# First version of a one-core graph layer plus routed feed-forward kernel: split-float32r adjacency product, on-chip expert placement, record scatter, pipelined expert units, all hand-synchronised

A Trainium2 kernel in raw Bass, reviewed for correctness before it was run.

## The reference

~~~python
import numpy as np
import jax
import jax.numpy as jnp
def _softmax(x, axis=-1):
    return jax.nn.softmax(x, axis=axis)
def _gelu(x):
    return jax.nn.gelu(x, approximate=True)
def _silu(x):
    return jax.nn.silu(x)
def _sigmoid(x):
    return jax.nn.sigmoid(x)
def _layernorm(x, axis=-1, eps=1e-05):
    m = jnp.mean(x, axis=axis, keepdims=True)
    v = jnp.var(x, axis=axis, keepdims=True)
    return (x - m) / jnp.sqrt(v + eps)
def _scatter_add(tgt, idx, src, axis=0):
    return tgt.at[idx].add(src)
def _segment_sum(src, seg, n):
    return jax.ops.segment_sum(src, seg, n)
kernel_name = 'mk_adj_ffn_d1_adj_r2_4bbfc5'
def setup_inputs(seed: int=0):
    np.random.seed(seed)
    _w = jnp.asarray
    def _rec_inputs():
        import jax
        import jax.numpy as jnp
        _gk = jax.random.key(seed)
        x = -8.776e-05 + 1 * jax.random.normal(jax.random.fold_in(_gk, 1), (10000, 128), jnp.float32)
        _a = jax.random.bernoulli(jax.random.fold_in(_gk, 2), 0.0016, (10000, 10000))
        _a = jnp.logical_or(_a, jnp.eye(10000, dtype=bool))
        _af = _a.astype(jnp.float32)
        _af = _af * jax.random.uniform(jax.random.fold_in(_gk, 3), (10000, 10000), jnp.float32, 0.05, 1)
        adj = _af
        return (x, adj)
    x, adj = _rec_inputs()
    def _L0_gnn_setup():
        import jax, jax.numpy as jnp
        import numpy as np
        N_USER = 10000
        N_ITEM = 10000
        HID = 128
        key = jax.random.key(seed)
        k1, k2, k3, k4, k5, k6, k7 = jax.random.split(key, 7)
        scale = 1.0 / np.sqrt(HID)
        return {'user_feat': jax.random.normal(k1, (N_USER, HID), dtype=jnp.float32), 'item_feat': jax.random.normal(k2, (N_ITEM, HID), dtype=jnp.float32), 'adj': jax.random.uniform(k3, (N_USER, N_ITEM), dtype=jnp.float32), 'W_item': jax.random.uniform(k4, (HID, HID), dtype=jnp.float32, minval=-scale, maxval=scale), 'b_item': jax.random.uniform(k5, (HID,), dtype=jnp.float32, minval=-scale, maxval=scale), 'W_user': jax.random.uniform(k6, (HID, HID), dtype=jnp.float32, minval=-scale, maxval=scale), 'b_user': jax.random.uniform(k7, (HID,), dtype=jnp.float32, minval=-scale, maxval=scale)}
    _L0_gnn_all = _L0_gnn_setup()
    _L0_gnn_in = {k: v for k, v in _L0_gnn_all.items() if k in ('item_feat', 'W_item', 'b_item', 'W_user', 'b_user')}
    del _L0_gnn_all
    def _L0_ffn_setup():
        import math
        import jax, jax.numpy as jnp
        import numpy as np
        CAPACITY_FACTOR = 1.25
        key = jax.random.key(seed)
        ks = jax.random.split(key, 5)
        B, L, D, F, E = (8, 4096, 128, 512, 8)
        h = jax.random.normal(ks[0], (B, L, D), dtype=jnp.float32)
        gate_w = jax.random.normal(ks[1], (D, E), dtype=jnp.float32) * 0.02
        gate_b = jnp.zeros((E,), dtype=jnp.float32)
        w1 = jax.random.normal(ks[2], (E, D, F), dtype=jnp.float32) * (1.0 / math.sqrt(D))
        b1 = jnp.zeros((E, F), dtype=jnp.float32)
        w2 = jax.random.normal(ks[3], (E, F, D), dtype=jnp.float32) * (1.0 / math.sqrt(F))
        b2 = jnp.zeros((E, D), dtype=jnp.float32)
        return {'h': h, 'gate_w': gate_w, 'gate_b': gate_b, 'w1': w1, 'b1': b1, 'w2': w2, 'b2': b2}
    _L0_ffn_all = _L0_ffn_setup()
    _L0_ffn_in = {k: v for k, v in _L0_ffn_all.items() if k in ('gate_w', 'gate_b', 'w1', 'b1', 'w2', 'b2')}
    del _L0_ffn_all
    return {'x': x, 'adj': adj, 'L0_gnn_item_feat': _L0_gnn_in['item_feat'], 'L0_gnn_W_item': _L0_gnn_in['W_item'], 'L0_gnn_b_item': _L0_gnn_in['b_item'], 'L0_gnn_W_user': _L0_gnn_in['W_user'], 'L0_gnn_b_user': _L0_gnn_in['b_user'], 'L0_ffn_gate_w': _L0_ffn_in['gate_w'], 'L0_ffn_gate_b': _L0_ffn_in['gate_b'], 'L0_ffn_w1': _L0_ffn_in['w1'], 'L0_ffn_b1': _L0_ffn_in['b1'], 'L0_ffn_w2': _L0_ffn_in['w2'], 'L0_ffn_b2': _L0_ffn_in['b2']}
def reference(x, adj, L0_gnn_item_feat, L0_gnn_W_item, L0_gnn_b_item, L0_gnn_W_user, L0_gnn_b_user, L0_ffn_gate_w, L0_ffn_gate_b, L0_ffn_w1, L0_ffn_b1, L0_ffn_w2, L0_ffn_b2):
    import jax
    import jax.numpy as jnp
    def _L0_gnn_ref(user_feat, item_feat, adj, W_item, b_item, W_user, b_user):
        import jax, jax.numpy as jnp
        import numpy as np
        N_USER = 10000
        N_ITEM = 10000
        HID = 128
        h = item_feat @ W_item.T + b_item
        b = user_feat @ W_user.T + b_user
        return jax.nn.relu(adj @ h + b)
    def _L0_ffn_ref(h, gate_w, gate_b, w1, b1, w2, b2):
        import math
        import jax, jax.numpy as jnp
        import numpy as np
        CAPACITY_FACTOR = 1.25
        B, L, D = h.shape
        E = gate_w.shape[1]
        T = B * L
        C = max(1, math.ceil(CAPACITY_FACTOR * T / E))
        x = h.reshape(T, D)
        logits = x @ gate_w + gate_b
        probs = jax.nn.softmax(logits, axis=-1)
        idx = jnp.argmax(probs, axis=-1)
        prb = jnp.take_along_axis(probs, idx[:, None], axis=1)[:, 0]
        one_hot = jax.nn.one_hot(idx, E, dtype=jnp.float32)
        pos = (jnp.cumsum(one_hot, axis=0) * one_hot).sum(-1).astype(jnp.int32) - 1
        kept = pos < C
        pos_safe = jnp.where(kept, pos, C)
        buf = jnp.zeros((E, C, D), dtype=h.dtype).at[idx, pos_safe].set(x, mode='drop')
        hmid = jax.nn.relu(jnp.einsum('ecd,edf->ecf', buf, w1) + b1[:, None, :])
        ybuf = jnp.einsum('ecf,efd->ecd', hmid, w2) + b2[:, None, :]
        pos_g = jnp.minimum(pos, C - 1)
        y_tok = ybuf[idx, pos_g] * (prb * kept)[:, None]
        y = y_tok.reshape(B, L, D)
        y = jnp.nan_to_num(y, nan=0.0, posinf=10000.0, neginf=-10000.0)
        return y
    x = x + _L0_gnn_ref(_layernorm(x, axis=-1), L0_gnn_item_feat, adj, L0_gnn_W_item, L0_gnn_b_item, L0_gnn_W_user, L0_gnn_b_user)
    x = x + _L0_ffn_ref(_layernorm(x, axis=-1)[None], L0_ffn_gate_w, L0_ffn_gate_b, L0_ffn_w1, L0_ffn_b1, L0_ffn_w2, L0_ffn_b2)[0]
    return x
_drawn_inputs = setup_inputs
def setup_inputs(seed=0):
    import zlib
    import numpy as np
    out = dict(_drawn_inputs(seed))
    spreads = {'L0_ffn_gate_b': (0.0, 0.1), 'L0_ffn_b1': (0.0, 0.8), 'L0_ffn_b2': (0.0, 0.797)}
    factors = {}
    for name, (base, spread) in spreads.items():
        noise = np.random.default_rng([zlib.crc32(name.encode()), seed]).standard_normal(out[name].shape)
        drawn = base * np.exp(spread * noise) if base else spread * noise
        out[name] = jnp.asarray(drawn.astype(out[name].dtype))
    for name, factor in factors.items():
        out[name] = (out[name] * factor).astype(out[name].dtype)
    return out
~~~

## The kernel

A first version; none has passed the check yet.

The kernel streams the dense adjacency in 20 blocks of 500 users. It splits each operand into a high and a low float32r part so that three fast matmuls approach fp32 accuracy, and it overlaps normalisation, gating and slot assignment of the previous block with the current product. Each kept token is scattered as a 132-word record into its expert's slots in DRAM. A software pipeline then runs 32 units of 392 slots through the experts and scatters the finished rows into the output. Dropped tokens keep the row stored by the first phase.

~~~python
from contextlib import ExitStack
import concourse.bass as bass
from concourse import mybir
ALU = mybir.AluOpType
ACT = mybir.ActivationFunctionType
AX = mybir.AxisListType
F32 = mybir.dt.float32
F32R = mybir.dt.float32r
U32 = mybir.dt.uint32
HID = 128
USERS = 10000
ITEMS = 10000
TILES = 4
TP = 125
BLOCK = TILES * TP
BLOCKS = USERS // BLOCK
FULL = ITEMS // 128
REM = ITEMS - FULL * 128
CHUNKS = FULL + 1
SIZES = [7, 6, 7, 6, 7, 6, 7, 6, 7, 6, 7, 7]
GROUPS = len(SIZES)
FIRST = [sum(SIZES[:g]) for g in range(GROUPS)]
GMAX = max(SIZES)
RAW = 3
SPLIT = 2
PER_RAW = GROUPS // RAW
HALF = GROUPS // 2
assert sum(SIZES) == CHUNKS and BLOCKS * BLOCK == USERS
EXPERTS = 8
FF = 512
FC = FF // 128
CAP = -(-5 * USERS // (4 * EXPERTS))
SLOT_P = 98
UNIT = 4 * SLOT_P
UNITS_E = -(-CAP // UNIT)
SLOTS_E = UNITS_E * UNIT
SLOTS = EXPERTS * SLOTS_E
UNITS = EXPERTS * UNITS_E
BODY = 2 * UNITS_E
REC = 132
C_GATE, C_RSTD, C_NB, C_TOK = 128, 129, 130, 131
NO_TOKEN = 16384
DROPPED = 1.0e6
EPS = 1e-5
CLIP = 1.0e4
W2 = FC * HID + FC + 1
COLS = {}
_at = 0
for _name, _n in (("ident", 128), ("tri", TP), ("rev", TILES * EXPERTS), ("tok", TILES), ("w_item", HID),
                  ("w_user", HID), ("b_item", HID), ("gate_w", EXPERTS), ("gate_b", TILES * EXPERTS),
                  ("b_user", 1)):
    COLS[_name] = (_at, _at + _n)
    _at += _n
NCONST = _at
def build(nc, adj_m, adj_r, items_t, x, consts, w1, w2, rec_d, out):
    ctx = ExitStack()
    with ctx:
        def sb(name, shape, dt=F32):
            return ctx.enter_context(nc.sbuf_tensor(name, shape, dt))
        def sem(name):
            return ctx.enter_context(nc.semaphore(name))
        cst = sb("cst", [128, NCONST])
        def const(name, rows=128):
            a, b = COLS[name]
            return cst[0:rows, a:b]
        ident = const("ident")
        h_hi = sb("h_hi", [128, CHUNKS * HID], F32R)
        h_lo = sb("h_lo", [128, CHUNKS * HID], F32R)
        raw = sb("raw", [128, RAW, GMAX * BLOCK])
        a_hi = sb("a_hi", [128, SPLIT, GMAX * BLOCK], F32R)
        a_lo = sb("a_lo", [128, SPLIT, GMAX * BLOCK], F32R)
        early = sb("early", [128, 3 * GMAX * HID])
        items = early[:, 0:2 * GMAX * HID].rearrange("p (r n) -> p r n", r=2)
        h_raw = early[:, 2 * GMAX * HID:3 * GMAX * HID]
        xb = sb("xb", [TP, TILES, HID])
        xl = sb("xl", [TP, TILES, HID])
        xlT = sb("xlT", [128, BLOCK])
        sum_a = sb("sum_a", [128, BLOCK])
        gnn = sb("gnn", [128, BLOCK])
        rec = sb("rec", [TP, TILES, REC])
        x2 = sb("x2", [TP, TILES, HID])
        x2T = sb("x2T", [128, BLOCK])
        zeros = sb("zeros", [128, 2 * REC])
        ones = sb("ones", [TP, TP])
        counts = sb("counts", [TP, EXPERTS])
        neghalf = sb("neghalf", [TP, TILES])
        quarters = sb("quarters", [TP, TILES])
        st = sb("st", [TP, TILES, 6])
        xst = sb("xst", [TP, TILES, 6])
        xw = sb("xw", [TP, TILES, 6])
        xrs = sb("xrs", [TP, TILES])
        xnb = sb("xnb", [TP, TILES])
        carrier_dve = sb("carrier_dve", [1, 1])
        w = sb("w", [TP, TILES, 6])
        carrier_pool = sb("carrier_pool", [TP, 1])
        lg = sb("lg", [TP, TILES, EXPERTS])
        lgm = sb("lgm", [TP, TILES, EXPERTS])
        mx = sb("mx", [TP, TILES])
        ex = sb("ex", [TP, TILES, EXPERTS])
        exs = sb("exs", [TP, TILES])
        wmask = sb("wmask", [TP, TILES, EXPERTS])
        best = sb("best", [TP, TILES])
        oh = sb("oh", [TP, TILES, EXPERTS])
        run = sb("run", [TP, TILES, EXPERTS])
        place = sb("place", [TP, TILES, EXPERTS])
        placed = sb("placed", [TP, TILES, EXPERTS])
        pos1 = sb("pos1", [TP, TILES])
        drop = sb("drop", [TP, TILES])
        slotf = sb("slotf", [TP, TILES])
        slot = sb("slot", [TP, TILES], U32)
        tok = sb("tok", [TP, TILES])
        wb1 = early[:, 0:2 * FF].rearrange("p (r n) -> p r n", r=2)
        wb2 = early[:, 2 * FF:2 * FF + 2 * W2].rearrange("p (r n) -> p r n", r=2)
        tail_at = [0]
        rawf = raw[:, :, :].rearrange("p r n -> p (r n)")
        def tail(rows, ring, *shape):
            n = 1
            for s in shape:
                n *= s
            a = tail_at[0]
            tail_at[0] += ring * n
            assert tail_at[0] <= RAW * GMAX * BLOCK
            v = rawf[0:rows, a:a + ring * n]
            if len(shape) == 1:
                return v.rearrange("p (r a) -> p r a", r=ring)
            return v.rearrange("p (r a b) -> p r a b", r=ring, a=shape[0])
        hm = tail(128, 2, FC, UNIT)
        recq = tail(SLOT_P, 4, 4, REC)
        x2q = tail(SLOT_P, 2, 4, HID)
        x2qT = tail(128, 2, UNIT)
        yT = tail(128, 2, UNIT)
        y = tail(SLOT_P, 2, 4, HID)
        ypos = tail(SLOT_P, 1, 4 * HID)
        yneg = xl[0:SLOT_P, :, :].rearrange("p j d -> p (j d)").unsqueeze(1)
        ymask = x2[0:SLOT_P, :, :].rearrange("p j d -> p (j d)").unsqueeze(1)
        yout = tail(SLOT_P, 2, 4, HID)
        toki = sb("toki", [SLOT_P, 4, 4], U32)
        bank = [ctx.enter_context(nc.psum_tensor(f"bank{i}", [128, 512], F32)) for i in range(8)]
        acc_a, acc_b, ps_gnn, ps_x, ps_g, ps_h0, ps_h1 = bank[:7]
        ps_logit = ps_g[0:TP, 0:TILES * EXPERTS].rearrange("p (j e) -> p j e", j=TILES)
        ps_count = bank[7][0:TP, 0:EXPERTS]
        ps_h = [ps_h0, ps_h1]
        ps_mid, ps_in, ps_y, ps_out = bank[0:4], bank[4], bank[5], bank[6]
        consts_loaded = sem("consts_loaded")
        zeros_set = sem("zeros_set")
        rec_cleared = sem("rec_cleared")
        set_up = sem("set_up")
        items_loaded = [sem(f"items_loaded{i}") for i in range(2)]
        h_product = sem("h_product")
        h_biased = sem("h_biased")
        h_hi_ready = sem("h_hi_ready")
        h_lo_ready = sem("h_lo_ready")
        raw_loaded = [sem(f"raw_loaded{i}") for i in range(RAW)]
        hi_ready = sem("hi_ready")
        lo_ready = sem("lo_ready")
        multiplied = sem("multiplied")
        x_loaded = sem("x_loaded")
        x_stats = sem("x_stats")
        x_norm = sem("x_norm")
        xl_ready = sem("xl_ready")
        xl_turned = sem("xl_turned")
        xlT_ready = sem("xlT_ready")
        a_taken = sem("a_taken")
        gnn_ready = sem("gnn_ready")
        gnn_turned = sem("gnn_turned")
        x1_ready = sem("x1_ready")
        x1_stored = sem("x1_stored")
        stats_ready = sem("stats_ready")
        norm_ready = sem("norm_ready")
        x2_ready = sem("x2_ready")
        x2_turned = sem("x2_turned")
        x2T_ready = sem("x2T_ready")
        logits_done = sem("logits_done")
        shifted = sem("shifted")
        exp_done = sem("exp_done")
        run_ready = sem("run_ready")
        count_done = sem("count_done")
        slots_ready = sem("slots_ready")
        scattered = sem("scattered")
        dve_chain = sem("dve_chain")
        pool_x_chain = sem("pool_x_chain")
        pool_x1_chain = sem("pool_x1_chain")
        weights_loaded = [sem(f"weights_loaded{i}") for i in range(2)]
        recq_loaded = [sem(f"recq_loaded{i}") for i in range(4)]
        x2q_ready = sem("x2q_ready")
        x2q_turned = sem("x2q_turned")
        x2qT_ready = sem("x2qT_ready")
        mid_done = sem("mid_done")
        hm_ready = sem("hm_ready")
        y_done = sem("y_done")
        yT_ready = sem("yT_ready")
        y_turned = sem("y_turned")
        y_ready = sem("y_ready")
        yout_ready = sem("yout_ready")
        y_gated = sem("y_gated")
        y_parts = sem("y_parts")
        toki_ready = sem("toki_ready")
        sent = [sem(f"sent{i}") for i in range(2)]
        class Chain:
            def __init__(self, eng, s, per):
                self.eng, self.s, self.per, self.n, self.base = eng, s, per, 0, 0
            def round(self, r):
                assert self.n in (0, self.per), (self.n, self.per)
                self.n, self.base = 0, r * self.per
            def did(self, ins):
                ins.then_inc(self.s, 1)
                self.n += 1
            def link(self, ins):
                self.did(ins)
                self.eng.wait_ge(self.s, self.base + self.n)
        def blocks(eng, body):
            body(0)
            with eng.Fori(1, BLOCKS) as b:
                body(b)
        def steps(eng, step):
            for k in range(BODY):
                step(0, k, k)
            with eng.Fori(1, UNITS // BODY) as i:
                for k in range(BODY):
                    step(i, k, None)
            for s in range(UNITS, UNITS + 3):
                step(s // BODY, s % BODY, s)
        def has(at, lag):
            return at is None or 0 <= at - lag < UNITS
        def group_cols(g):
            return SIZES[g] * BLOCK
        def loads(b, g):
            extra = 1 if g % RAW == (GROUPS - 1) % RAW else 0
            return (b * (PER_RAW + extra) + g // RAW + 1 + (1 if g == GROUPS - 1 else 0)) * 16
        def wait_on_dve(dve, s, n):
            dve.wait_ge(s, n)
            nc.vector.memset(carrier_dve[:, :], 0.0)
        def wait_on_pool(pool, s, n):
            pool.wait_ge(s, n)
            nc.gpsimd.tensor_tensor(carrier_pool[:, :], ones[:, 0:1], ones[:, 0:1], ALU.add)
        block = ctx.enter_context(nc.Block())
        @block.sync
        def _(sp):
            x_rows = x.rearrange("(r j) d -> r (j d)", j=TILES)
            out_rows = out.rearrange("(r j) d -> r (j d)", j=TILES)
            parts = ((0, 112), (112, TP))
            def load_items(g):
                if g >= 2:
                    sp.wait_ge(h_product, g - 1)
                a = FIRST[g] * 128
                b = min(a + SIZES[g] * 128, ITEMS)
                sp.dma_start(items[:, g % 2, 0:b - a], items_t[:, a:b]).then_inc(items_loaded[g % 2], 16)
            def load_x(b):
                for lo, hi in parts:
                    sp.dma_start(xb[lo:hi, :, :].rearrange("p j d -> p (j d)"),
                                 x_rows[bass.ds(b * TP + lo, hi - lo), :]).then_inc(x_loaded, 16)
            def body(b):
                first = isinstance(b, int)
                for g in range(GROUPS):
                    if first:
                        load_items(g)
                    if not first or g >= RAW:
                        sp.wait_ge(lo_ready, b * GROUPS + g - RAW + 1)
                    last = g == GROUPS - 1
                    n = (SIZES[g] - last) * BLOCK
                    a = FIRST[g] * BLOCK
                    adj_b = adj_m[b] if first else adj_m[bass.ds(b, 1), :, :].rearrange("o p n -> (o p) n")
                    sp.dma_start(raw[:, g % RAW, 0:n], adj_b[:, a:a + n],
                                 max_dma_last_dim=16384).then_inc(raw_loaded[g % RAW], 16)
                    if last:
                        rem_b = adj_r[b] if first else adj_r[bass.ds(b, 1), :, :].rearrange("o p n -> (o p) n")
                        sp.dma_start(raw[0:REM, g % RAW, n:n + BLOCK], rem_b).then_inc(raw_loaded[g % RAW], 16)
                    if first and g == 3:
                        load_x(b)
                    if not first and g == 6:
                        sp.wait_ge(x1_ready, b)
                        load_x(b)
                        for lo, hi in parts:
                            sp.dma_start(out_rows[bass.ds((b - 1) * TP + lo, hi - lo), :],
                                         rec[lo:hi, :, 0:HID]).then_inc(x1_stored, 16)
            sp.dma_start(cst[:, :], consts).then_inc(consts_loaded, 16)
            blocks(sp, body)
            sp.wait_ge(x1_ready, BLOCKS)
            for lo, hi in parts:
                sp.dma_start(out_rows[(BLOCKS - 1) * TP + lo:(BLOCKS - 1) * TP + hi, :],
                             rec[lo:hi, :, 0:HID]).then_inc(x1_stored, 16)
            def load_weights(e, slot_, wait):
                if wait:
                    sp.wait_ge(yT_ready, (e - 1) * UNITS_E)
                w1_e = w1[bass.ds(e, 1), :, :].rearrange("o p n -> (o p) n")
                w2_e = w2[bass.ds(e, 1), :, :].rearrange("o p n -> (o p) n")
                sp.dma_start(wb1[:, slot_, :], w1_e).then_inc(weights_loaded[slot_], 16)
                sp.dma_start(wb2[:, slot_, :], w2_e).then_inc(weights_loaded[slot_], 16)
            rec_units = rec_d.rearrange("(r j) c -> r (j c)", j=4)
            def load_rec(q, k, wait):
                if wait:
                    sp.wait_ge(yout_ready, q - 3)
                sp.dma_start(recq[:, k % 4, :, :].rearrange("p j c -> p (j c)"),
                             rec_units[bass.ds(q * SLOT_P, SLOT_P), :]).then_inc(recq_loaded[k % 4], 16)
            sp.wait_ge(h_lo_ready, GROUPS)
            load_weights(0, 0, False)
            load_weights(1, 1, False)
            sp.wait_ge(scattered, BLOCKS * TILES * 16)
            for k in range(BODY):
                load_rec(k, k, k >= 4)
            with sp.Fori(1, UNITS // BODY) as i:
                for k in range(BODY):
                    if k % UNITS_E == 2:
                        load_weights(i * 2 + k // UNITS_E, k // UNITS_E, True)
                    load_rec(i * BODY + k, k, True)
            sp.wait_ge(x1_stored, BLOCKS * 32)
            for k in range(2):
                sp.wait_ge(sent[k], UNITS // 2 * 64)
        @block.scalar
        def _(act):
            act.wait_ge(zeros_set, 1)
            act.dma_start(rec_d.rearrange("(p a r) c -> p a (r c)", p=128, r=2),
                          zeros[:, :].unsqueeze(1).broadcast_to([128, SLOTS // 256, 2 * REC])
                          ).then_inc(rec_cleared, 16)
            act.wait_ge(consts_loaded, 16)
            def h_high(g):
                act.wait_ge(h_biased, g + 1)
                a, n = FIRST[g] * HID, SIZES[g] * HID
                m = n - HID if g == GROUPS - 1 else n
                last = nc.scalar.copy(h_hi[:, a:a + m], h_raw[:, 0:m])
                if m < n:
                    last = nc.scalar.copy(h_hi[0:REM, a + m:a + n], h_raw[0:REM, m:n])
                last.then_inc(h_hi_ready, 1)
            def high(b, g):
                act.wait_ge(raw_loaded[g % RAW], loads(b, g))
                if not isinstance(b, int) or g >= SPLIT:
                    act.wait_ge(multiplied, b * GROUPS + g - SPLIT + 1)
                m = group_cols(g)
                nc.scalar.copy(a_hi[:, g % SPLIT, 0:m], raw[:, g % RAW, 0:m]).then_inc(hi_ready, 1)
            def take_a(b):
                act.wait_ge(multiplied, b * GROUPS + HALF)
                if not isinstance(b, int):
                    act.wait_ge(gnn_ready, b)
                nc.scalar.activation(sum_a[:, :], acc_a[:, 0:BLOCK], ACT.Identity,
                                     bias=const("b_user")).then_inc(a_taken, 1)
            def normalize_x(b):
                act.wait_ge(x_norm, b + 1)
                if not isinstance(b, int):
                    act.wait_ge(xl_turned, b)
                for j in range(TILES):
                    last = nc.scalar.activation(xl[:, j, :], xb[:, j, :], ACT.Identity,
                                                scale=xrs[:, j:j + 1], bias=xnb[:, j:j + 1])
                last.then_inc(xl_ready, 1)
            def take_xl(b):
                act.wait_ge(xl_turned, b + 1)
                if not isinstance(b, int):
                    act.wait_ge(multiplied, b * GROUPS)
                nc.scalar.copy(xlT[:, :], ps_x[:, 0:BLOCK]).then_inc(xlT_ready, 1)
            def normalize_x1(n):
                act.wait_ge(norm_ready, n + 1)
                if not isinstance(n, int):
                    act.wait_ge(x2_turned, n)
                for j in range(TILES):
                    last = nc.scalar.activation(x2[:, j, :], rec[:, j, 0:HID], ACT.Identity,
                                                scale=rec[:, j, C_RSTD:C_RSTD + 1],
                                                bias=rec[:, j, C_NB:C_NB + 1])
                last.then_inc(x2_ready, 1)
            def take_x2(n):
                act.wait_ge(x2_turned, n + 1)
                nc.scalar.copy(x2T[:, :], ps_x[:, 0:BLOCK]).then_inc(x2T_ready, 1)
            def exps(n):
                act.wait_ge(shifted, n + 1)
                nc.scalar.activation(ex[:, :, :], lgm[:, :, :], ACT.Exp).then_inc(exp_done, 1)
            def body(b):
                first = isinstance(b, int)
                for g in range(GROUPS):
                    if first:
                        h_high(g)
                    high(b, g)
                    if not first:
                        {5: normalize_x1, 7: take_x2, 10: exps}.get(g, lambda n: None)(b - 1)
                    {8: normalize_x, 9: take_a, 10: take_xl}.get(g, lambda b: None)(b)
            blocks(act, body)
            normalize_x1(BLOCKS - 1)
            take_x2(BLOCKS - 1)
            exps(BLOCKS - 1)
            def bias_of(k, lag, col):
                return wb2[:, (k - lag) // UNITS_E % 2, FC * HID + col:FC * HID + col + 1]
            def step(i, k, at):
                s = i * BODY + k
                if has(at, 0):
                    act.wait_ge(x2q_turned, s + 1)
                    if at is None or at >= 2:
                        act.wait_ge(mid_done, (s - 1) * FC)
                    nc.scalar.copy(x2qT[:, k % 2, :], ps_in[:, 0:UNIT]).then_inc(x2qT_ready, 1)
                if has(at, 1):
                    if at is None or at - 1 >= 2:
                        act.wait_ge(y_done, s - 2)
                    for f in range(FC):
                        act.wait_ge(mid_done, (s - 1) * FC + f + 1)
                        nc.scalar.activation(hm[:, (k - 1) % 2, f, :], ps_mid[f][:, 0:UNIT], ACT.Relu,
                                             bias=bias_of(k, 1, f)).then_inc(hm_ready, 1)
                if has(at, 2):
                    act.wait_ge(y_done, s - 1)
                    if at is None or at - 2 >= 2:
                        act.wait_ge(y_turned, s - 3)
                    nc.scalar.activation(yT[:, k % 2, :], ps_y[:, 0:UNIT], ACT.Identity,
                                         bias=bias_of(k, 2, FC)).then_inc(yT_ready, 1)
            steps(act, step)
        @block.vector
        def _(dve):
            v = nc.vector
            chain = Chain(dve, dve_chain, 18)
            rev = const("rev", TP).rearrange("p (j e) -> p j e", j=TILES)
            gate_b = const("gate_b", TP).rearrange("p (j e) -> p j e", j=TILES)
            def each(t):
                return t[:, :].unsqueeze(2).broadcast_to([TP, TILES, EXPERTS])
            def h_bias(g):
                dve.wait_ge(h_product, g + 1)
                if g >= 1:
                    dve.wait_ge(h_lo_ready, g)
                n = SIZES[g]
                m = n - 1 if g == GROUPS - 1 else n
                for c0, c1 in ((0, 4), (4, m)):
                    last = v.tensor_tensor(
                        h_raw[:, c0 * HID:c1 * HID].rearrange("p (c d) -> p c d", d=HID),
                        ps_h[c0 // 4][:, 0:(c1 - c0) * HID].rearrange("p (c d) -> p c d", d=HID),
                        const("b_item").unsqueeze(1).broadcast_to([128, c1 - c0, HID]), ALU.add)
                if m < n:
                    last = v.tensor_tensor(h_raw[0:REM, m * HID:n * HID],
                                           ps_h[1][0:REM, (m - 4) * HID:(n - 4) * HID],
                                           const("b_item", REM), ALU.add)
                last.then_inc(h_biased, 1)
            def h_low(g):
                dve.wait_ge(h_hi_ready, g + 1)
                a, n = FIRST[g] * HID, SIZES[g] * HID
                m = n - HID if g == GROUPS - 1 else n
                last = v.tensor_tensor(h_lo[:, a:a + m], h_raw[:, 0:m], h_hi[:, a:a + m].bitcast(F32), ALU.subtract)
                if m < n:
                    last = v.tensor_tensor(h_lo[0:REM, a + m:a + n], h_raw[0:REM, m:n],
                                           h_hi[0:REM, a + m:a + n].bitcast(F32), ALU.subtract)
                last.then_inc(h_lo_ready, 1)
            def low(b, g):
                dve.wait_ge(hi_ready, b * GROUPS + g + 1)
                m = group_cols(g)
                v.tensor_tensor(a_lo[:, g % SPLIT, 0:m], raw[:, g % RAW, 0:m],
                                a_hi[:, g % SPLIT, 0:m].bitcast(F32), ALU.subtract).then_inc(lo_ready, 1)
            def x_statistics(b):
                dve.wait_ge(x_loaded, 32 * (b + 1))
                if not isinstance(b, int):
                    dve.wait_ge(x_norm, b)
                for j in range(TILES):
                    last = v.bn_stats(xst[:, j, :], xb[:, j, :])
                last.then_inc(x_stats, 1)
            def sum_gnn(n):
                dve.wait_ge(multiplied, (n + 1) * GROUPS)
                dve.wait_ge(a_taken, n + 1)
                v.tensor_tensor(gnn[:, :], acc_b[:, 0:BLOCK], sum_a[:, :], ALU.add).then_inc(gnn_ready, 1)
            def add_x(n):
                chain.round(n)
                dve.wait_ge(gnn_turned, n + 1)
                if not isinstance(n, int) or n > 0:
                    dve.wait_ge(scattered, n * (TILES * 16))
                    dve.wait_ge(x1_stored, n * 32)
                v.scalar_tensor_tensor(out=rec[:, :, 0:HID],
                                       in0=ps_gnn[0:TP, :].rearrange("p (j d) -> p j d", j=TILES), scalar=0.0,
                                       in1=xb[:, :, :], op0=ALU.max, op1=ALU.add).then_inc(x1_ready, 1)
                dve.wait_ge(x1_ready, n + 1)
                for j in range(TILES):
                    last = v.bn_stats(st[:, j, :], rec[:, j, 0:HID])
                last.then_inc(stats_ready, 1)
            def choose(n):
                dve.wait_ge(logits_done, n + 1)
                chain.link(v.tensor_tensor(lg[:, :, :], ps_logit, gate_b, ALU.add))
                chain.link(v.tensor_reduce(mx[:, :], lg[:, :, :], AX.X, ALU.max))
                v.tensor_tensor(lgm[:, :, :], lg[:, :, :], each(mx), ALU.subtract).then_inc(shifted, 1)
                dve.wait_ge(shifted, n + 1)
                chain.link(v.scalar_tensor_tensor(out=wmask[:, :, :], in0=lgm[:, :, :], scalar=0.0, in1=rev,
                                                  op0=ALU.is_ge, op1=ALU.mult))
                chain.link(v.tensor_reduce(best[:, :], wmask[:, :, :], AX.X, ALU.max))
                chain.link(v.tensor_tensor(oh[:, :, :], rev, each(best), ALU.is_equal))
                chain.did(v.tensor_copy(run[:, 0, :], oh[:, 0, :]))
                chain.link(v.tensor_tensor(run[:, 1, :], oh[:, 0, :], oh[:, 1, :], ALU.add))
                chain.link(v.tensor_tensor(run[:, 2, :], run[:, 1, :], oh[:, 2, :], ALU.add))
                v.tensor_tensor(run[:, 3, :], run[:, 2, :], oh[:, 3, :], ALU.add).then_inc(run_ready, 1)
            def assign(n):
                dve.wait_ge(count_done, n + 1)
                dve.wait_ge(run_ready, n + 1)
                chain.link(v.tensor_tensor(place[:, :, :], run[:, :, :],
                                           ps_count.unsqueeze(1).broadcast_to([TP, TILES, EXPERTS]), ALU.add))
                chain.link(v.tensor_tensor(placed[:, :, :], place[:, :, :], oh[:, :, :], ALU.mult))
                chain.link(v.tensor_reduce(pos1[:, :], placed[:, :, :], AX.X, ALU.add))
                chain.did(v.tensor_scalar(drop[:, :], pos1[:, :], float(CAP), DROPPED, ALU.is_gt, ALU.mult))
                chain.did(v.scalar_tensor_tensor(out=slotf[:, :], in0=best[:, :], scalar=-float(SLOTS_E),
                                                 in1=pos1[:, :], op0=ALU.mult, op1=ALU.add))
                chain.did(v.tensor_tensor(counts[:, :], counts[:, :], run[:, 3, :], ALU.add))
                dve.wait_ge(exp_done, n + 1)
                chain.did(v.tensor_reduce(exs[:, :], ex[:, :, :], AX.X, ALU.add))
                chain.link(v.tensor_copy(rec[:, :, C_TOK:C_TOK + 1], tok[:, :].unsqueeze(2)))
                chain.did(v.reciprocal(rec[:, :, C_GATE:C_GATE + 1], exs[:, :].unsqueeze(2)))
                chain.did(v.tensor_scalar(tok[:, :], tok[:, :], float(BLOCK), None, ALU.add))
                v.scalar_tensor_tensor(out=slot[:, :], in0=slotf[:, :], scalar=float(SLOTS - 1),
                                       in1=drop[:, :], op0=ALU.add, op1=ALU.add).then_inc(slots_ready, 1)
            def body(b):
                first = isinstance(b, int)
                for g in range(GROUPS):
                    if first:
                        h_bias(g)
                        h_low(g)
                    low(b, g)
                    if not first:
                        {1: sum_gnn, 3: add_x, 9: choose, 11: assign}.get(g, lambda n: None)(b - 1)
                    if g == 6:
                        x_statistics(b)
            v.memset(zeros[:, :], 0.0).then_inc(zeros_set, 1)
            v.memset(ones[:, :], 1.0).then_inc(set_up, 1)
            v.memset(counts[:, :], 0.0).then_inc(set_up, 1)
            v.memset(neghalf[:, :], -0.5).then_inc(set_up, 1)
            v.memset(quarters[:, :], 0.25).then_inc(set_up, 1)
            dve.wait_ge(consts_loaded, 16)
            v.tensor_copy(tok[:, :], const("tok", TP)).then_inc(set_up, 1)
            dve.wait_ge(set_up, 5)
            blocks(dve, body)
            for stage in (sum_gnn, add_x, choose, assign):
                stage(BLOCKS - 1)
            def step(i, k, at):
                s = i * BODY + k
                if has(at, 0):
                    r = k % 4
                    dve.wait_ge(recq_loaded[r], (i * (BODY // 4) + k // 4 + 1) * 16)
                    if at is None or at >= 2:
                        dve.wait_ge(x2q_turned, s - 1)
                    for j in range(4):
                        last = v.tensor_scalar(x2q[:, k % 2, j, :], recq[:, r, j, 0:HID],
                                               recq[:, r, j, C_RSTD:C_RSTD + 1], recq[:, r, j, C_NB:C_NB + 1],
                                               ALU.mult, ALU.add)
                    last.then_inc(x2q_ready, 1)
                    if at is None or at >= 4:
                        dve.wait_ge(sent[k % 2], (i * (BODY // 2) + k // 2 - 1) * 64)
                    v.tensor_scalar(toki[:, r, :].unsqueeze(2), recq[:, r, :, C_TOK:C_TOK + 1],
                                    float(NO_TOKEN), None, ALU.add).then_inc(toki_ready, 1)
                if has(at, 3):
                    u, r = (k - 3) % 2, (k - 3) % 4
                    dve.wait_ge(y_turned, s - 2)
                    if at is None or at - 3 >= 2:
                        dve.wait_ge(yout_ready, s - 4)
                    yf = y[:, u, :, :].rearrange("p j d -> p (j d)")
                    v.tensor_tensor(y[:, u, :, :], ps_out[0:SLOT_P, :].rearrange("p (j d) -> p j d", j=4),
                                    recq[:, r, :, C_GATE:C_GATE + 1].broadcast_to([SLOT_P, 4, HID]),
                                    ALU.mult).then_inc(y_gated, 1)
                    dve.wait_ge(y_gated, s - 2)
                    v.tensor_scalar(ypos[:, 0, :], yf, 0.0, CLIP, ALU.max, ALU.min)
                    v.tensor_scalar(yneg[:, 0, :], yf, 0.0, -CLIP, ALU.min, ALU.max)
                    v.tensor_scalar(ymask[:, 0, :].bitcast(U32), yf, 0.0, 0.0, ALU.mult,
                                    ALU.not_equal).then_inc(y_parts, 1)
                    dve.wait_ge(y_parts, (s - 3) * 2 + 1)
                    v.tensor_tensor(ypos[:, 0, :], ypos[:, 0, :], yneg[:, 0, :], ALU.add).then_inc(y_parts, 1)
                    wait_on_dve(dve, y_parts, (s - 2) * 2)
                    v.copy_predicated(yf, ymask[:, 0, :].bitcast(U32), ypos[:, 0, :]).then_inc(y_ready, 1)
            steps(dve, step)
        @block.gpsimd
        def _(pool):
            p = nc.gpsimd
            def norm(sums, w, rstd, nb, chain, done):
                def cell(k):
                    return w[:, :, k:k + 1]
                total, diff, sq, diff2, quarter, var = map(cell, range(6))
                chain.did(p.tensor_tensor(total, sums[:, :, 1:2], sums[:, :, 4:5], ALU.add))
                chain.did(p.tensor_tensor(diff, sums[:, :, 1:2], sums[:, :, 4:5], ALU.subtract))
                chain.link(p.tensor_tensor(sq, sums[:, :, 2:3], sums[:, :, 5:6], ALU.add))
                chain.did(p.tensor_tensor(diff2, diff, diff, ALU.mult))
                chain.did(p.tensor_scalar(total, total, -0.5, None, ALU.mult))
                chain.link(p.tensor_scalar(sq, sq, 1.0 / HID, EPS, ALU.mult, ALU.add))
                chain.link(p.tensor_tensor(quarter, diff2, quarters[:, :].unsqueeze(2), ALU.mult))
                chain.link(p.tensor_tensor(var, quarter, sq, ALU.add))
                chain.link(p.tensor_tensor(rstd, var, neghalf[:, :].unsqueeze(2), ALU.pow))
                p.tensor_tensor(nb, total, rstd, ALU.mult).then_inc(done, 1)
            x_chain = Chain(pool, pool_x_chain, 9)
            x1_chain = Chain(pool, pool_x1_chain, 9)
            def norm_x(b):
                x_chain.round(b)
                if not isinstance(b, int):
                    pool.wait_ge(xl_ready, b)
                pool.wait_ge(x_stats, b + 1)
                norm(xst, xw, xrs[:, :].unsqueeze(2), xnb[:, :].unsqueeze(2), x_chain, x_norm)
            def norm_x1(n):
                x1_chain.round(n)
                pool.wait_ge(stats_ready, n + 1)
                norm(st, w, rec[:, :, C_RSTD:C_RSTD + 1], rec[:, :, C_NB:C_NB + 1], x1_chain, norm_ready)
            def scatter(n):
                wait_on_pool(pool, slots_ready, n + 1)
                for j in range(TILES):
                    p.indirect_dma_start(rec_d, bass.IndirectOffsetOnAxis(ap=slot[:, j:j + 1], axis=0),
                                         rec[:, j, :], None, bounds_check=SLOTS - 1,
                                         oob_is_err=False).then_inc(scattered, 16)
            pool.wait_ge(set_up, 5)
            norm_x(0)
            pool.wait_ge(rec_cleared, 16)
            with pool.Fori(1, BLOCKS) as b:
                norm_x1(b - 1)
                norm_x(b)
                scatter(b - 1)
            norm_x1(BLOCKS - 1)
            scatter(BLOCKS - 1)
            pool.wait_ge(x1_stored, BLOCKS * 32)
            def step(i, k, at):
                s = i * BODY + k
                if has(at, 3):
                    u, r = (k - 3) % 2, (k - 3) % 4
                    pool.wait_ge(y_ready, s - 2)
                    if at is None or at - 3 >= 2:
                        pool.wait_ge(sent[u], (i * (BODY // 2) + (k - 3) // 2) * 64)
                    p.tensor_tensor(yout[:, u, :, :], y[:, u, :, :], recq[:, r, :, 0:HID],
                                    ALU.add).then_inc(yout_ready, 1)
                    pool.wait_ge(toki_ready, s - 2)
                    wait_on_pool(pool, yout_ready, s - 2)
                    for j in range(4):
                        p.indirect_dma_start(out, bass.IndirectOffsetOnAxis(ap=toki[:, r, j:j + 1], axis=0),
                                             yout[:, u, j, :], None, bounds_check=USERS - 1,
                                             oob_is_err=False).then_inc(sent[u], 16)
            steps(pool, step)
        @block.tensor
        def _(pe):
            def h_chunks(g):
                pe.wait_ge(items_loaded[g % 2], 16 * (g // 2 + 1))
                if g >= 1:
                    pe.wait_ge(h_biased, g)
                for c in range(SIZES[g]):
                    m = REM if FIRST[g] + c == FULL else 128
                    last = nc.tensor.matmul(ps_h[c // 4][0:m, (c % 4) * HID:(c % 4 + 1) * HID],
                                            items[:, g % 2, c * 128:c * 128 + m], const("w_item"),
                                            start=True, stop=True)
                last.then_inc(h_product, 1)
            def group(b, g):
                first = isinstance(b, int)
                acc = (acc_a if g < HALF else acc_b)[:, 0:BLOCK]
                if first:
                    pe.wait_ge(h_hi_ready, g + 1)
                    pe.wait_ge(h_lo_ready, g + 1)
                elif g == 0:
                    pe.wait_ge(a_taken, b)
                elif g == HALF:
                    pe.wait_ge(gnn_ready, b)
                pe.wait_ge(hi_ready, b * GROUPS + g + 1)
                for part in range(2):
                    if part:
                        pe.wait_ge(lo_ready, b * GROUPS + g + 1)
                    for c in range(SIZES[g]):
                        m = REM if FIRST[g] + c == FULL else 128
                        k = FIRST[g] + c
                        opens = g in (0, HALF) and c == 0 and part == 0
                        closes = g in (HALF - 1, GROUPS - 1) and c == SIZES[g] - 1 and part == 1
                        h_high, h_low = h_hi[0:m, k * HID:(k + 1) * HID], h_lo[0:m, k * HID:(k + 1) * HID]
                        a = (a_lo if part else a_hi)[0:m, g % SPLIT, c * BLOCK:(c + 1) * BLOCK]
                        last = nc.tensor.matmul(acc, h_high, a, start=opens, stop=closes)
                        if not part:
                            nc.tensor.matmul(acc, h_low, a, start=False, stop=False)
                last.then_inc(multiplied, 1)
            def turn_x(b):
                pe.wait_ge(xl_ready, b + 1)
                if not isinstance(b, int):
                    pe.wait_ge(x2T_ready, b)
                for j in range(TILES):
                    last = nc.tensor.transpose(ps_x[:, j * TP:(j + 1) * TP], xl[:, j, :], ident[0:TP, 0:TP])
                last.then_inc(xl_turned, 1)
            def users(b):
                pe.wait_ge(xlT_ready, b + 1)
                nc.tensor.matmul(acc_b[:, 0:BLOCK], const("w_user"), xlT[:, :], start=False, stop=False)
            def turn_gnn(n):
                pe.wait_ge(gnn_ready, n + 1)
                if not isinstance(n, int) or n > 0:
                    pe.wait_ge(x1_ready, n)
                for j in range(TILES):
                    last = nc.tensor.transpose(ps_gnn[0:TP, j * HID:(j + 1) * HID], gnn[:, j * TP:(j + 1) * TP],
                                               ident)
                last.then_inc(gnn_turned, 1)
            def turn_x2(n):
                pe.wait_ge(x2_ready, n + 1)
                pe.wait_ge(xlT_ready, n + 1)
                for j in range(TILES):
                    last = nc.tensor.transpose(ps_x[:, j * TP:(j + 1) * TP], x2[:, j, :], ident[0:TP, 0:TP])
                last.then_inc(x2_turned, 1)
            def logits(n):
                pe.wait_ge(x2T_ready, n + 1)
                for j in range(TILES):
                    last = nc.tensor.matmul(ps_logit[:, j, :], x2T[:, j * TP:(j + 1) * TP], const("gate_w"),
                                            start=True, stop=True)
                last.then_inc(logits_done, 1)
            def count(n):
                pe.wait_ge(run_ready, n + 1)
                nc.tensor.matmul(ps_count, const("tri", TP), run[:, 3, :], start=True, stop=False)
                nc.tensor.matmul(ps_count, ones[:, :], counts[:, :], start=False, stop=True).then_inc(count_done, 1)
            def body(b):
                first = isinstance(b, int)
                for g in range(GROUPS):
                    if first:
                        h_chunks(g)
                    group(b, g)
                    if not first:
                        {1: turn_gnn, 5: turn_x2, 7: logits, 9: count}.get(g, lambda n: None)(b - 1)
                    {8: turn_x, 10: users}.get(g, lambda b: None)(b)
            pe.wait_ge(consts_loaded, 16)
            pe.wait_ge(set_up, 5)
            blocks(pe, body)
            for stage in (turn_gnn, turn_x2, logits, count):
                stage(BLOCKS - 1)
            def step(i, k, at):
                s = i * BODY + k
                if has(at, 0):
                    pe.wait_ge(x2q_ready, s + 1)
                    if at is None or at >= 1:
                        pe.wait_ge(x2qT_ready, s)
                    for j in range(4):
                        last = nc.tensor.transpose(ps_in[:, j * SLOT_P:(j + 1) * SLOT_P], x2q[:, k % 2, j, :],
                                                   ident[0:SLOT_P, 0:SLOT_P])
                    last.then_inc(x2q_turned, 1)
                if has(at, 3):
                    pe.wait_ge(yT_ready, s - 2)
                    if at is None or at >= 4:
                        pe.wait_ge(y_gated, s - 3)
                    for j in range(4):
                        last = nc.tensor.transpose(ps_out[0:SLOT_P, j * HID:(j + 1) * HID],
                                                   yT[:, (k - 3) % 2, j * SLOT_P:(j + 1) * SLOT_P], ident)
                    last.then_inc(y_turned, 1)
                if has(at, 1):
                    w = (k - 1) // UNITS_E % 2
                    pe.wait_ge(weights_loaded[w], (i + (k - 1) // BODY + 1) * 32)
                    pe.wait_ge(x2qT_ready, s)
                    for f in range(FC):
                        if at is None or at >= 2:
                            pe.wait_ge(hm_ready, (s - 2) * FC + f + 1)
                        nc.tensor.matmul(ps_mid[f][:, 0:UNIT], wb1[:, w, f * 128:(f + 1) * 128],
                                         x2qT[:, (k - 1) % 2, :], start=True, stop=True).then_inc(mid_done, 1)
                if has(at, 2):
                    w = (k - 2) // UNITS_E % 2
                    pe.wait_ge(hm_ready, (s - 1) * FC)
                    if at is None or at >= 3:
                        pe.wait_ge(yT_ready, s - 2)
                    for f in range(FC):
                        last = nc.tensor.matmul(ps_y[:, 0:UNIT], wb2[:, w, f * HID:(f + 1) * HID],
                                                hm[:, (k - 2) % 2, f, :], start=(f == 0), stop=(f == FC - 1))
                    last.then_inc(y_done, 1)
            steps(pe, step)
def kernel(x, adj, L0_gnn_item_feat, L0_gnn_W_item, L0_gnn_b_item, L0_gnn_W_user, L0_gnn_b_user,
           L0_ffn_gate_w, L0_ffn_gate_b, L0_ffn_w1, L0_ffn_b1, L0_ffn_w2, L0_ffn_b2):
    import numpy as np
    import concourse.bacc as bacc
    from concourse.bass_utils import run_bass_kernel_spmd
    adj_t = np.asarray(adj).reshape(BLOCKS, TP, TILES, ITEMS).transpose(0, 3, 2, 1)
    adj_m = np.ascontiguousarray(
        adj_t[:, :FULL * 128].reshape(BLOCKS, FULL, 128, TILES, TP).transpose(0, 2, 1, 3, 4)
    ).reshape(BLOCKS, 128, FULL * BLOCK)
    adj_r = np.ascontiguousarray(adj_t[:, FULL * 128:]).reshape(BLOCKS, REM, BLOCK)
    consts = np.zeros((128, NCONST), np.float32)
    def put(name, a):
        lo, hi = COLS[name]
        consts[:a.shape[0], lo:hi] = a
    q = np.arange(TP)
    put("ident", np.eye(128, dtype=np.float32))
    put("tri", (q[:, None] < q[None, :]).astype(np.float32))
    put("rev", np.tile((EXPERTS - np.arange(EXPERTS)).astype(np.float32), (TP, TILES)))
    put("tok", (q[:, None] * TILES + np.arange(TILES)[None, :] - NO_TOKEN).astype(np.float32))
    put("w_item", np.asarray(L0_gnn_W_item).T)
    put("w_user", np.asarray(L0_gnn_W_user).T)
    put("b_item", np.tile(np.asarray(L0_gnn_b_item), (128, 1)))
    put("gate_w", np.asarray(L0_ffn_gate_w))
    put("gate_b", np.tile(np.asarray(L0_ffn_gate_b), (TP, TILES)))
    put("b_user", np.asarray(L0_gnn_b_user).reshape(HID, 1))
    arrays = {
        "adj_m": adj_m,
        "adj_r": adj_r,
        "items_t": np.ascontiguousarray(np.asarray(L0_gnn_item_feat).T),
        "x": np.ascontiguousarray(np.asarray(x)),
        "consts": consts,
        "w1": np.ascontiguousarray(np.asarray(L0_ffn_w1)),
        "w2": np.concatenate([
            np.asarray(L0_ffn_w2).reshape(EXPERTS, FC, 128, HID).transpose(0, 2, 1, 3).reshape(EXPERTS, 128, FC * HID),
            np.asarray(L0_ffn_b1).reshape(EXPERTS, FC, 128).transpose(0, 2, 1),
            np.asarray(L0_ffn_b2).reshape(EXPERTS, HID, 1)], axis=2),
    }
    nc = bacc.Bacc("TRN2", target_bir_lowering=False, num_devices=1)
    aps = [nc.dram_tensor(name, a.shape, mybir.dt.from_np(a.dtype), kind="ExternalInput").ap()
           for name, a in arrays.items()]
    rec_d = nc.dram_tensor("records", (SLOTS, REC), F32, kind="Internal").ap()
    out = nc.dram_tensor("out", (USERS, HID), F32, kind="ExternalOutput").ap()
    build(nc, *aps, rec_d, out)
    r = run_bass_kernel_spmd(nc, [arrays], core_ids=[0])
    return r.results[0]["out"]
~~~

## The check

The check is the build for the chip, then a run in the instruction-level simulator with its race detector on. The run must end, and the outputs must be finite and agree with the reference within bounds. The ways it can end:

A. it passes
B. a data race: two accesses to the same memory (SBUF, PSUM or DRAM) that nothing orders, a PSUM bank conflict among them
C. a semaphore race: a wait that different increments can meet, or an increment or clear that is not ordered with a wait and can change what the wait sees
D. deadlock or hang: instructions wait on each other for ever, whether the build finds the cycle, the simulator stops, or the run times out
E. NaN or inf turns up in an output or on the way
F. wrong values: finite, but they differ from the reference by more than the check allows
G. a read of memory that was never written or still holds another tile's data, or an access out of bounds
H. the build refuses the kernel: no space, an operand or instruction that the hardware rules do not allow, or a check of the builder such as low-precision accumulation
I. the chip stops the program with an error

## The review, before the run

**Adjacency ring.** SP refills `raw` after `sp.wait_ge(lo_ready, b * GROUPS + g - RAW + 1)`. `lo_ready` follows `hi_ready`, so both readers of the slot are finished. Ring 2 gets five DMAs per block, and `loads` counts 5 with `extra`. The group 11 wait asks for both transfers. ACT copies all 3500 columns of group 11, but partitions 16-127 of the last chunk were loaded in groups 2 and 8. They are stale, initialised, and never read by the matmul (`[0:m]`).

**a_hi, a_lo.** ACT waits for `multiplied` of group g-2. DVE inherits that through `hi_ready`. Safe.

**PSUM, first phase.**
- `acc_a` reopens after `a_taken >= b`, `acc_b` after `gnn_ready >= b`. `users` adds inside the open `acc_b` group with `start=False`.
- `ps_x` alternates: `turn_x2` waits for `xlT_ready`, `turn_x` for `x2T_ready`.
- `ps_gnn` is guarded by `x1_ready`.
- `ps_logit` and `ps_count` are ordered through `run_ready`.
- No bank has two engines on it at once.

**rec.** `add_x` waits for `scattered >= n*64` and `x1_stored >= n*32`, both complete totals. The Pool statistics reach the scatter through `norm_ready`, ACT, PE, DVE and `slots_ready`. `normalize_x1(19)` skips its `x2_turned` wait because n is an int. ACT had already waited for 19 in `take_x2(18)`, so this is safe.

**Chains.** `choose` and `assign` make 8 + 10 = 18 increments. `norm` makes 9. Both match `per`, and every read-after-write inside them is linked.

**Deadlock, first phase.** Within block b the order is add_x (DVE 3), norm_x1, normalize_x1 (ACT 5), turn_x2 (PE 5), take_x2 (ACT 7), logits (PE 7), choose (DVE 9), count (PE 9), assign (DVE 11). Each waits only on earlier work, and the tail repeats the order.

**Slots.** `slot = pos1 - (8-e)*1568 + 12543 = e*1568 + pos1 - 1`. Positions above 1563 gain 1e6 and are skipped. Cleared records hold token 0, so `toki` is 16384 > 9999 and is skipped; their gate is 0. The clear precedes the scatter (`rec_cleared`).

**Expert pipeline.**
- `recq`: unit q waits for `yout_ready >= q-3`, which means unit q-4 is finished.
- `toki`: `(4i + k//2 - 1)*64` is exactly unit s-4.
- Weights: at k=0, `(k-1)//BODY` is -1, giving i*32 for slot 1. In the epilogue that is 128, equal to four loads. The reload waits for all of expert e-2.
- `hm`, `yT`, `x2qT`, `ps_mid`, `ps_y` and `ps_out` match their waits in prologue, loop and epilogue. PE step s needs only ACT step s-1, so there is no cycle.
- In the epilogue DVE no longer waits on `sent`. `dve.wait_ge(y_gated, s - 2)` still puts the previous `copy_predicated` first, given in-order completion.

**Aliases.** `tail` uses 10400 of 10500 words. `wb2` ends at 2058 of 2688. Both areas are free by then through `scattered` and `h_lo_ready`. `xl` and `x2` are reused after PE's last transposes.

**Output.** First-phase rows are complete (`x1_stored, BLOCKS * 32`) before Pool scatters to `out`, and row indices are unique.

**Space.** About 212,020 bytes per partition. The Trainium skill (SBUF) leaves about 208 KiB, or 212,992. With 32-byte rounding roughly 600 bytes remain. Tight, but it fits.

**Numerics.** The variance merge with 0.25·diff² is right for 64 even and 64 odd elements. The dropped lo·lo product is negligible. An argmax flip needs a logit gap near 1e-7, which is unlikely.

**Least trust.** The store `out_rows[...] <- rec[lo:hi, :, 0:HID]` pairs `[112, 512]` with `[112, 4, 128]`. Element counts and order agree, but every other `dma_start` matches shapes exactly, so a strict builder check would refuse it. Second is a race detector that treats an indirect scatter as touching its whole target, since four are in flight together. Third is the SBUF margin.

A 53%, B 11%, C 4%, D 6%, E 2%, F 7%, G 3%, H 13%, I 1%.

Forecast: A

## The result

The version passed the check.

## Why

The pass leaves no fault to explain. The lines below hold the riskiest places. Every broken variant named here is not run.

**Remainder chunk.** The last chunk has `REM` = 16 rows, yet `high` copies all 3500 columns of group 11 on 128 partitions. Columns 3000-3499 of ring slot 2 were filled by group 2, a seven-chunk group, so rows 16-127 are stale but written. The matmul then reads `[0:m]` only. Had groups 2, 5 and 8 all held six chunks, the first block's copy would have read bytes never written.

**DMA counts.** Each wait asks for the sum of everything issued so far on its semaphore. Ring slot 2 takes five transfers a block, which `loads` counts through `extra` and the final `+ 1`. For `sent`, DVE at step s waits for `(i * (BODY // 2) + k // 2 - 1) * 64`. That covers the same-parity units up to s-4. Unit s-2 has not been sent, because DVE produces its `y_ready` only at step s+1. A lower count would let `toki` be rewritten while a scatter may still use it.

**Chains.** `chain.did` increments and `chain.link` also waits. The `tok` copy is linked after `drop`, `slotf`, `counts` and `exs`. One wait therefore covers what the reciprocal and the `slot` instruction read, as well as the later update of `tok`. The per-round counts, 8 + 10 = 18 and 9, match `per`, so `base` stays right across loop trips.

**PSUM.** `acc_a` reopens after `a_taken`, and `acc_b` after `gnn_ready`. `users` joins at group 10 with `start=False`, while the `acc_b` group opened at group 6 is still open. `start=True` there would clear the bank's written bits and overwrite the partial sum of groups 6 to 10 with the `users` product, and group 11 would add to that alone.

**Weight reload.** In trip i=1, SP issues expert 2's load before `load_rec` at k=2. PE at step 9 runs unit 8's first product before unit 7's second, so unit 7 cannot finish without those weights. `load_rec` for unit 11 waits for `yout_ready` 8, which means unit 7. Placing the weight load after that call would close a cycle through SP, PE, ACT, DVE and Pool. As written, the load comes first.

**Phase change.** `recq` and its neighbours lie in `raw`, and the weights lie in `early`. SP waits for `h_lo_ready` before writing weights and for all 1280 counts of `scattered` before writing records. The last scatter follows DVE's last read of `raw`.

**Routing.** `slot` reduces to e*1568 + pos1 - 1. Positions past 1563 gain 1e6 and fall outside `bounds_check`. Cleared records give row 16384, also outside. Dropped tokens keep the row stored in the first phase, because no record of theirs is scattered. Pool waits for `x1_stored` at 640 before its first write to `out`, so no first-phase store can land on a finished row.

**Builder.** The pass shows that the SBUF total fits. It also shows that a `[112, 512]` destination with a `[112, 4, 128]` source is accepted.

**Not settled.** One passing run does not show how much numerical margin remains, whether any argmax came near a tie, or which waits are redundant. The non-finite repair with `copy_predicated` executed, but nothing shown says that its mask was ever set.

## On a chip

A simulator pass leaves open how a chip rounds on float32r and uint32 writes; nothing shown settles this. It also leaves open same-engine visibility. The Trainium skill (VectorE: DVE Perf Modes) measures stale reads between dependent VectorE instructions without a semaphore, and the code puts waits on those dependences: the chains in `choose` and `assign`, and `set_up`, `h_hi_ready`, `x1_ready`, `shifted`, `run_ready`, `y_gated` and `y_parts` elsewhere. The first `y_parts` increment sits on the `ymask` instruction, so that wait covers `ypos` and `yneg` only if VectorE instructions finish in order.

## The review in hindsight

The forecast was right. What decided it was counting waits as complete totals: `loads` with five transfers on ring slot 2, the `sent` count landing on unit s-4, and 128 for the epilogue's weight wait. Checking that rows 16-127 of the last chunk were stale but initialised closed one possible read of unwritten memory.

One step was too short: "PE step s needs only ACT step s-1, so there is no cycle." PE also waits on `weights_loaded` and, through DVE, on `recq_loaded`. SP feeds both and itself waits on `yT_ready` and `yout_ready`, so the possible cycle runs through SP. The conclusion holds, but it depends on where `if k % UNITS_E == 2` places the load relative to `load_rec`. Tracing units 7, 8 and 11 would have shown that.

The place named as least trusted, the store with unequal shapes, was accepted. The review had already noted that element counts and order agree.

## What to carry to other kernels

In a hand-synchronised pipeline, list every engine that feeds a step, the load queue included, and trace a full circle through it before ruling out deadlock. The program order of a prefetch among other waiting loads can decide the matter. For DMA semaphores, check that each wait equals the total issued so far and that no later transfer on the same semaphore can be in flight while a counted one still is. The Trainium skill (DMA: Bandwidth & Descriptors) warns that early increments of a later transfer can otherwise meet the wait.
